# Handshake between the query/key bf16 split and its spill to DRAM, with the schedule constants tidied

A Trainium2 kernel in raw Bass, reviewed for correctness before it was run.

## The reference

~~~python
import numpy as np
import jax
import jax.numpy as jnp
def _softmax(x, axis=-1):
    return jax.nn.softmax(x, axis=axis)
def _gelu(x):
    return jax.nn.gelu(x, approximate=True)
def _silu(x):
    return jax.nn.silu(x)
def _sigmoid(x):
    return jax.nn.sigmoid(x)
def _layernorm(x, axis=-1, eps=1e-05):
    m = jnp.mean(x, axis=axis, keepdims=True)
    v = jnp.var(x, axis=axis, keepdims=True)
    return (x - m) / jnp.sqrt(v + eps)
def _scatter_add(tgt, idx, src, axis=0):
    return tgt.at[idx].add(src)
def _segment_sum(src, seg, n):
    return jax.ops.segment_sum(src, seg, n)
kernel_name = 'mk_seq_postln_d1_jaxref_r8_38d937'
def setup_inputs(seed: int=0):
    np.random.seed(seed)
    _w = jnp.asarray
    def _L0_attn_setup():
        import jax, jax.numpy as jnp
        import numpy as np
        B, T, D_IN, D_STATE = (4, 512, 128, 256)
        key = jax.random.key(seed)
        k_u, k_wi, k_wo = jax.random.split(key, 3)
        u = jax.random.normal(k_u, (B, T, D_IN), dtype=jnp.float32)
        W_in = jax.random.normal(k_wi, (D_STATE, D_IN), dtype=jnp.float32) / np.sqrt(D_IN)
        W_out = jax.random.normal(k_wo, (D_IN, D_STATE), dtype=jnp.float32) / np.sqrt(D_STATE)
        log_lambda = jnp.ones((D_STATE,), dtype=jnp.float32) * 2.0
        D = jnp.ones((D_IN,), dtype=jnp.float32) * 0.1
        return {'u': u, 'W_in': W_in, 'log_lambda': log_lambda, 'W_out': W_out, 'D': D}
    _L0_attn_in = _L0_attn_setup()
    def _L0_ffn_setup():
        import jax, jax.numpy as jnp
        import numpy as np
        DIM = 128
        NQ = 16
        NKV = 4
        HD = DIM // NQ
        HID = 256
        E = 8
        B, S = (1, 128)
        EPS = 1e-06
        def rmsnorm(x, w):
            ms = jnp.mean(x * x, axis=-1, keepdims=True)
            return w * (x * jax.lax.rsqrt(ms + EPS))
        def rope_tables(seq_len, head_dim):
            inv_freq = 1.0 / 10000.0 ** (jnp.arange(0, head_dim, 2, dtype=jnp.float32) / head_dim)
            t = jnp.arange(seq_len, dtype=jnp.float32)
            freqs = jnp.einsum('i,j->ij', t, inv_freq)
            return (jnp.cos(freqs), jnp.sin(freqs))
        def apply_rope(x, cos, sin):
            c = cos[None, :, None, :]
            s = sin[None, :, None, :]
            half = x.shape[-1] // 2
            x1, x2 = (x[..., :half], x[..., half:])
            return jnp.concatenate([x1 * c - x2 * s, x1 * s + x2 * c], axis=-1)
        def _forward(x, ln1_w, ln2_w, Wq, bq, Wk, bk, Wv, bv, qn_w, kn_w, Wg, bg, Wo, bo, Wr, br, W1, b1, W2, b2):
            batch, seq, _ = x.shape
            cos, sin = rope_tables(seq, HD)
            h = rmsnorm(x, ln1_w)
            q = (h @ Wq + bq).reshape(batch, seq, NQ, HD)
            k = (h @ Wk + bk).reshape(batch, seq, NKV, HD)
            v = (h @ Wv + bv).reshape(batch, seq, NKV, HD)
            q = rmsnorm(apply_rope(q, cos, sin), qn_w)
            k = rmsnorm(apply_rope(k, cos, sin), kn_w)
            rep = NQ // NKV
            k = jnp.repeat(k, rep, axis=2)
            v = jnp.repeat(v, rep, axis=2)
            scores = jnp.einsum('bthd,bshd->bhts', q, k) / np.sqrt(HD)
            causal = jnp.tril(jnp.ones((seq, seq), dtype=bool))
            scores = jnp.where(causal[None, None], scores, -jnp.inf)
            attn = jax.nn.softmax(scores, axis=-1)
            out = jnp.einsum('bhts,bshd->bthd', attn, v)
            gate = jax.nn.sigmoid(out @ Wg + bg)
            out = (out * gate).reshape(batch, seq, DIM)
            x = x + out @ Wo + bo
            h2 = rmsnorm(x, ln2_w)
            logits = h2 @ Wr + br
            top1 = jnp.argmax(logits, axis=-1).reshape(-1)
            xt = h2.reshape(-1, DIM)
            u = jnp.einsum('td,edf->tef', xt, W1) + b1
            u1, u2 = (u[..., :HID], u[..., HID:])
            act = u1 * jax.nn.sigmoid(u2)
            y_all = jnp.einsum('teh,ehd->ted', act, W2) + b2
            y = jnp.take_along_axis(y_all, top1[:, None, None], axis=1)[:, 0, :]
            return x + y.reshape(batch, seq, DIM)
        key = jax.random.key(seed)
        ks = jax.random.split(key, 20)
        sc = lambda fan_in: 1.0 / np.sqrt(fan_in)
        d = {}
        d['x'] = jax.random.normal(ks[0], (B, S, DIM), dtype=jnp.float32)
        d['ln1_w'] = jnp.ones((DIM,), jnp.float32)
        d['ln2_w'] = jnp.ones((DIM,), jnp.float32)
        d['Wq'] = jax.random.normal(ks[1], (DIM, DIM), jnp.float32) * sc(DIM)
        d['bq'] = jnp.zeros((DIM,), jnp.float32)
        d['Wk'] = jax.random.normal(ks[2], (DIM, HD * NKV), jnp.float32) * sc(DIM)
        d['bk'] = jnp.zeros((HD * NKV,), jnp.float32)
        d['Wv'] = jax.random.normal(ks[3], (DIM, HD * NKV), jnp.float32) * sc(DIM)
        d['bv'] = jnp.zeros((HD * NKV,), jnp.float32)
        d['qn_w'] = jnp.ones((HD,), jnp.float32)
        d['kn_w'] = jnp.ones((HD,), jnp.float32)
        d['Wg'] = jax.random.normal(ks[4], (HD, HD), jnp.float32) * sc(HD)
        d['bg'] = jnp.zeros((HD,), jnp.float32)
        d['Wo'] = jax.random.normal(ks[5], (DIM, DIM), jnp.float32) * sc(DIM)
        d['bo'] = jnp.zeros((DIM,), jnp.float32)
        d['Wr'] = jax.random.normal(ks[6], (DIM, E), jnp.float32) * sc(DIM)
        d['br'] = jnp.zeros((E,), jnp.float32)
        d['W1'] = jax.random.normal(ks[7], (E, DIM, 2 * HID), jnp.float32) * sc(DIM)
        d['b1'] = jnp.zeros((E, 2 * HID), jnp.float32)
        d['W2'] = jax.random.normal(ks[8], (E, HID, DIM), jnp.float32) * sc(HID)
        d['b2'] = jnp.zeros((E, DIM), jnp.float32)
        return d
    _L0_ffn_in = _L0_ffn_setup()
    _d = {'L0_attn_u': _L0_attn_in['u'], 'L0_attn_W_in': _L0_attn_in['W_in'], 'L0_attn_log_lambda': _L0_attn_in['log_lambda'], 'L0_attn_W_out': _L0_attn_in['W_out'], 'L0_attn_D': _L0_attn_in['D'], 'L0_ffn_ln1_w': _L0_ffn_in['ln1_w'], 'L0_ffn_ln2_w': _L0_ffn_in['ln2_w'], 'L0_ffn_Wq': _L0_ffn_in['Wq'], 'L0_ffn_bq': _L0_ffn_in['bq'], 'L0_ffn_Wk': _L0_ffn_in['Wk'], 'L0_ffn_bk': _L0_ffn_in['bk'], 'L0_ffn_Wv': _L0_ffn_in['Wv'], 'L0_ffn_bv': _L0_ffn_in['bv'], 'L0_ffn_qn_w': _L0_ffn_in['qn_w'], 'L0_ffn_kn_w': _L0_ffn_in['kn_w'], 'L0_ffn_Wg': _L0_ffn_in['Wg'], 'L0_ffn_bg': _L0_ffn_in['bg'], 'L0_ffn_Wo': _L0_ffn_in['Wo'], 'L0_ffn_bo': _L0_ffn_in['bo'], 'L0_ffn_Wr': _L0_ffn_in['Wr'], 'L0_ffn_br': _L0_ffn_in['br'], 'L0_ffn_W1': _L0_ffn_in['W1'], 'L0_ffn_b1': _L0_ffn_in['b1'], 'L0_ffn_W2': _L0_ffn_in['W2'], 'L0_ffn_b2': _L0_ffn_in['b2']}
    _x0 = _d['L0_attn_u']
    _d['L0_attn_u'] = jax.random.normal(jax.random.fold_in(jax.random.key(seed), 1), (4, 1024, 128), dtype=_x0.dtype)
    del _x0
    return _d
def reference(L0_attn_u, L0_attn_W_in, L0_attn_log_lambda, L0_attn_W_out, L0_attn_D, L0_ffn_ln1_w, L0_ffn_ln2_w, L0_ffn_Wq, L0_ffn_bq, L0_ffn_Wk, L0_ffn_bk, L0_ffn_Wv, L0_ffn_bv, L0_ffn_qn_w, L0_ffn_kn_w, L0_ffn_Wg, L0_ffn_bg, L0_ffn_Wo, L0_ffn_bo, L0_ffn_Wr, L0_ffn_br, L0_ffn_W1, L0_ffn_b1, L0_ffn_W2, L0_ffn_b2):
    def _L0_attn_ref(u, W_in, log_lambda, W_out, D):
        import jax, jax.numpy as jnp
        import numpy as np
        B, T, D_IN, D_STATE = (4, 512, 128, 256)
        lam = jax.nn.sigmoid(log_lambda)
        u_proj = jnp.einsum('btd,sd->bts', u, W_in)
        def step(x, up_t):
            x = lam * x + (1.0 - lam) * up_t
            return (x, x)
        x0 = jnp.zeros((u.shape[0], W_in.shape[0]), dtype=u.dtype)
        _, xs = jax.lax.scan(step, x0, jnp.swapaxes(u_proj, 0, 1))
        xs = jnp.swapaxes(xs, 0, 1)
        y = jnp.einsum('bts,ds->btd', xs, W_out) + u * D
        return y
    def _L0_ffn_ref(x, ln1_w, ln2_w, Wq, bq, Wk, bk, Wv, bv, qn_w, kn_w, Wg, bg, Wo, bo, Wr, br, W1, b1, W2, b2):
        import jax, jax.numpy as jnp
        import numpy as np
        DIM = 128
        NQ = 16
        NKV = 4
        HD = DIM // NQ
        HID = 256
        E = 8
        B, S = (1, 128)
        EPS = 1e-06
        def rmsnorm(x, w):
            ms = jnp.mean(x * x, axis=-1, keepdims=True)
            return w * (x * jax.lax.rsqrt(ms + EPS))
        def rope_tables(seq_len, head_dim):
            inv_freq = 1.0 / 10000.0 ** (jnp.arange(0, head_dim, 2, dtype=jnp.float32) / head_dim)
            t = jnp.arange(seq_len, dtype=jnp.float32)
            freqs = jnp.einsum('i,j->ij', t, inv_freq)
            return (jnp.cos(freqs), jnp.sin(freqs))
        def apply_rope(x, cos, sin):
            c = cos[None, :, None, :]
            s = sin[None, :, None, :]
            half = x.shape[-1] // 2
            x1, x2 = (x[..., :half], x[..., half:])
            return jnp.concatenate([x1 * c - x2 * s, x1 * s + x2 * c], axis=-1)
        def _forward(x, ln1_w, ln2_w, Wq, bq, Wk, bk, Wv, bv, qn_w, kn_w, Wg, bg, Wo, bo, Wr, br, W1, b1, W2, b2):
            batch, seq, _ = x.shape
            cos, sin = rope_tables(seq, HD)
            h = rmsnorm(x, ln1_w)
            q = (h @ Wq + bq).reshape(batch, seq, NQ, HD)
            k = (h @ Wk + bk).reshape(batch, seq, NKV, HD)
            v = (h @ Wv + bv).reshape(batch, seq, NKV, HD)
            q = rmsnorm(apply_rope(q, cos, sin), qn_w)
            k = rmsnorm(apply_rope(k, cos, sin), kn_w)
            rep = NQ // NKV
            k = jnp.repeat(k, rep, axis=2)
            v = jnp.repeat(v, rep, axis=2)
            scores = jnp.einsum('bthd,bshd->bhts', q, k) / np.sqrt(HD)
            causal = jnp.tril(jnp.ones((seq, seq), dtype=bool))
            scores = jnp.where(causal[None, None], scores, -jnp.inf)
            attn = jax.nn.softmax(scores, axis=-1)
            out = jnp.einsum('bhts,bshd->bthd', attn, v)
            gate = jax.nn.sigmoid(out @ Wg + bg)
            out = (out * gate).reshape(batch, seq, DIM)
            x = x + out @ Wo + bo
            h2 = rmsnorm(x, ln2_w)
            logits = h2 @ Wr + br
            top1 = jnp.argmax(logits, axis=-1).reshape(-1)
            xt = h2.reshape(-1, DIM)
            u = jnp.einsum('td,edf->tef', xt, W1) + b1
            u1, u2 = (u[..., :HID], u[..., HID:])
            act = u1 * jax.nn.sigmoid(u2)
            y_all = jnp.einsum('teh,ehd->ted', act, W2) + b2
            y = jnp.take_along_axis(y_all, top1[:, None, None], axis=1)[:, 0, :]
            return x + y.reshape(batch, seq, DIM)
        return _forward(x, ln1_w, ln2_w, Wq, bq, Wk, bk, Wv, bv, qn_w, kn_w, Wg, bg, Wo, bo, Wr, br, W1, b1, W2, b2)
    x = L0_attn_u
    x = _layernorm(x + _L0_attn_ref(x, L0_attn_W_in, L0_attn_log_lambda, L0_attn_W_out, L0_attn_D), axis=-1)
    x = _layernorm(x + _L0_ffn_ref(x, L0_ffn_ln1_w, L0_ffn_ln2_w, L0_ffn_Wq, L0_ffn_bq, L0_ffn_Wk, L0_ffn_bk, L0_ffn_Wv, L0_ffn_bv, L0_ffn_qn_w, L0_ffn_kn_w, L0_ffn_Wg, L0_ffn_bg, L0_ffn_Wo, L0_ffn_bo, L0_ffn_Wr, L0_ffn_br, L0_ffn_W1, L0_ffn_b1, L0_ffn_W2, L0_ffn_b2), axis=-1)
    return x
_drawn_inputs = setup_inputs
def setup_inputs(seed=0):
    import zlib
    import numpy as np
    out = dict(_drawn_inputs(seed))
    spreads = {'L0_attn_log_lambda': (2.0, 0.2),
     'L0_attn_D': (0.10000000149011612, 0.2),
     'L0_ffn_ln1_w': (1.0, 0.2),
     'L0_ffn_ln2_w': (1.0, 0.2),
     'L0_ffn_bq': (0.0, 0.1),
     'L0_ffn_bk': (0.0, 0.303),
     'L0_ffn_bv': (0.0, 0.1),
     'L0_ffn_qn_w': (1.0, 0.2),
     'L0_ffn_kn_w': (1.0, 0.2),
     'L0_ffn_bg': (0.0, 0.309),
     'L0_ffn_bo': (0.0, 0.1),
     'L0_ffn_br': (0.0, 0.1),
     'L0_ffn_b1': (0.0, 0.285),
     'L0_ffn_b2': (0.0, 0.1)}
    factors = {}
    for name, (base, spread) in spreads.items():
        noise = np.random.default_rng([zlib.crc32(name.encode()), seed]).standard_normal(out[name].shape)
        drawn = base * np.exp(spread * noise) if base else spread * noise
        out[name] = jnp.asarray(drawn.astype(out[name].dtype))
    for name, factor in factors.items():
        out[name] = (out[name] * factor).astype(out[name].dtype)
    return out
~~~

## The kernel before

This version passed the check below.

Parts that the change does not touch are left out, as marked.

~~~python
from contextlib import ExitStack
import numpy as np
import concourse.bass as bass
from concourse import mybir
F32 = mybir.dt.float32
BF16 = mybir.dt.bfloat16
I32 = mybir.dt.int32
ALU = mybir.AluOpType
ACT = mybir.ActivationFunctionType
AX_X = mybir.AxisListType.X
P = 128
B, T, D = 4, 1024, 128
STATE = 256
SH = STATE // P
NQ, NKV, HD = 16, 4, 8
GH = NQ // NKV
QW, KW = NQ * HD, NKV * HD
HID, E = 256, 8
LN_EPS, RMS_EPS = 1e-5, 1e-6
CH = 512
NC = T // CH
TQ = CH // P
NT = T // P
CHUNKS = B * NC
RSQRT_MAGIC = float(0x5F3759DF)
SHIFT_FROM = 60.0
PARTS = 3
TERMS = PARTS * PARTS
RH = 2 * HD
RCOLS = GH * RH + GH
TOKENS = B * T
REGION = TOKENS + P
SPARE = E * REGION
FULL = TOKENS // P
TILES = TOKENS // P + E
RING = 8
GROUP = 4
PAIR = 2
ROW = 2 * D + 4
BIAS = 2 * HID + D
assert TILES % RING == 0
SPARE_BASE = SPARE - FULL * P
ENTRIES = TILES + 2
ROWS = SPARE_BASE + ENTRIES * P
def attention_units():
    units, subs = [], []
    for c in range(NC):
        for g in range(NKV):
            last = TQ * (c + 1) - 1
            for i in range(last + 1):
                width = CH - P * max(0, i - TQ * c)
                unit = dict(g=g, c=c, i=i, w=width, diag=i >= TQ * c, first=i == 0, last=i == last, subs=[],
                            out=c * NKV + g)
                heads = [(0, 1), (2, 3)] if width > CH // 2 else [(0, 1, 2, 3)]
                for hs in heads:
                    unit["subs"].append(len(subs))
                    subs.append((len(units), hs))
                units.append(unit)
    n = 0
    for u in units:
        u["masks_before"] = n
        n += u["diag"]
    return units, subs
UNITS, SUBS = attention_units()
NU, NS, NM = len(UNITS), len(SUBS), sum(u["diag"] for u in UNITS)
NO = NC * NKV
LAST = {(u["c"], u["g"]): n for n, u in enumerate(UNITS) if u["last"]}
PROBS = 3
assert NU % PROBS == 0 and NS % 2 == 0 and NO % 2 == 0
RUNS = {"A0": (1, 0), "A1": (1, 1), "C1": (-1, 1), "C0": (0, 0), "P1": (0, 1)}
BANKLESS = ("gate", "scatter0", "scatter1", "scatter2", "scatter3")
AT_A = dict(up0=0, up1=1, z=11, x1T=34, qkv01=38, qkv23=39, qT=66, kT=68)
AT_C = dict(row0=5, row1=7, row2=9, row3=11, gate=35, ogT=37, proj=45, h2T=83, logits=87, rank=96,
            scatter0=98, scatter1=98.5, scatter2=99, scatter3=99.5)
AT_A1 = AT_A | dict(up0=0)
AT_C0 = AT_C | dict(row0=5)
AT_P1 = dict(qkv01=0, qkv23=1, qT=20, kT=21)
AT_A0 = dict(up0=25, up1=26, z=34, x1T=50, qkv01=54, qkv23=55, qT=78, kT=80)
def unit_time(unit):
    return len(unit["subs"]) * 0.19 + GH * unit["w"] * 0.833e-3
def plan(first_half, second_half):
    total, now = sum(unit_time(u) for u in UNITS), 0.0
    start = []
    for unit in UNITS:
        start.append(now / total * 200)
        now += unit_time(unit)
    pieces = []
    for half, runs in enumerate((first_half, second_half)):
        for run, at in runs:
            pieces += [(100 * half + t, run, name) for name, t in at.items()]
    pieces.sort(key=lambda x: x[0])
    steps, u = [[] for _ in UNITS], 0
    for t, run, name in pieces:
        while u + 1 < NU and (start[u] < t or sum(n not in BANKLESS for _, n in steps[u]) >= 2
                              or (run[0] == "C" and any(r == run for r, _ in steps[u]) and u < NU - 1)):
            u += 1
        steps[u].append((run, name))
    return steps
FIRST = dict(w_in=STATE, log_lam=SH, d_col=1, ln1_col=1, qn_col=1, kn_col=1, idm=P)
SECOND = dict(w_out=SH * D, w_qkv=QW + 2 * KW, b_qkv=QW + 2 * KW, cos_t=NT * HD, sin_t=NT * HD)
LATE = dict(mix=RCOLS, w_o=D, bo_b=D, w_r=E, br_b=E, rank8=E, ones_sq=P, before=P, region_of=E, tile_steps=FULL,
            bg_b=NQ * HD, norm_rows=2 * HD, ln2_col=1, token_no=B * NT + TILES, tile_no=ENTRIES, expert_no=E)
A0, A1, C0, C1 = ("A0", AT_A), ("A1", AT_A1), ("C0", AT_C0), ("C1", AT_C)
PLANS = {"first": plan((("P1", AT_P1), ("A0", AT_A0)), (A1, C0)), "steady": plan((A0, C1), (A1, C0)), "last": plan((C1,), (C0,))}
UPS = ("up0", "up1")
PRO = [("A0", n) for n in UPS] + [("A1", n) for n in UPS] + [("A0", n) for n in ("z", "x1T", "qkv01", "qkv23", "qT", "kT")] \
    + [("A1", "z"), ("A1", "x1T")]
EPI = [("C1", n) for n in AT_C]
def number(pieces):
    return {p: j for j, p in enumerate([p for p in pieces if p[1] not in BANKLESS])}
FILLS = {"before": number(PRO), "after": number(EPI), **{k: number(sum(v, [])) for k, v in PLANS.items()}}
N_FIRST = len(FILLS["before"])
N_STEADY = len(FILLS["steady"])
N_OFF = N_FIRST + len(FILLS["first"]) - N_STEADY
assert N_STEADY % 2 == 0
def fillings(kind, b, run):
    where = fillings("before", -1, "A1") if run == "P1" else {}
    for (r, name), j in FILLS[kind].items():
        if r != run:
            continue
        if kind in ("before", "first"):
            n = j + (N_FIRST if kind == "first" else 0)
            where[name] = n % 2, n // 2
        else:
# ... lines 125 to 129 left out
def block_kernel(nc, uT, first_in, second_in, late_in, W1, b1, W2, b2, out):
    with ExitStack() as ctx:
        def sb(name, shape, dt=F32):
            return ctx.enter_context(nc.sbuf_tensor(name, shape, dt))
        def sem(name):
            return ctx.enter_context(nc.semaphore(name))
        def fields(name, columns):
            whole = sb(name, [P, sum(columns.values())])
            views, at = {}, 0
            for field, n in columns.items():
# ... lines 140 to 162 left out
        w_1 = sb("w_1", [P, E, 2 * HID])
        bias = sb("bias", [PARTS, E, BIAS], BF16)
        ones_bf = sb("ones_bf", [PARTS, P], BF16)
        zero_rows = sb("zero_rows", [P, ROW])
        w_2 = sb("w_2", [P, E, 2, D])
        u_sb = sb("u_sb", [P, NC, CH])
        xs = sb("xs", [P, NC, SH, CH])
        stats = sb("stats", [P, TQ, 6])
        mv = sb("mv", [P, TQ, 2])
# ... lines 172 to 187 left out
        v_next = sb("v_next", [P, NT, KW])
        q_parts = sb("q_parts", [P, PARTS, T], BF16)
        k_parts = sb("k_parts", [KW, PARTS, T], BF16)
        resid = sb("resid", [P, B * NT, D])
        q_spill = nc.dram_tensor("q_spill", (NC, PARTS, HD, NQ, CH), BF16, kind="Internal").ap()
        k_spill = nc.dram_tensor("k_spill", (NC, NKV, PARTS, HD, CH), BF16, kind="Internal").ap()
        qT = sb("qT", [P, NC, NQ, CH], BF16)
        kT = sb("kT", [P, NKV, T], BF16)
        v_pad = sb("v_pad", [P, NT, NKV, 32])
# ... lines 197 to 199 left out
        bias_in, bias_rest = early[:, 0:BIAS], early[:, BIAS:2 * BIAS]
        bias_split = early[:, 2 * BIAS:2 * BIAS + PARTS * BIAS // 2].bitcast(BF16).rearrange("e (p x) -> e p x", p=PARTS)
        r_den = sb("r_den", [P, TQ, NQ])
        o_n = sb("o_n", [P, TQ, NQ, HD])
# ... lines 204 to 222 left out
        xs_rows = nc.dram_tensor("xs_rows", (ROWS, ROW), F32, kind="Internal").ap()
# ... lines 224 to 252 left out
        S2 = [ctx.enter_context(nc.psum_tensor(f"scores{i}", [P, 2, CH], F32)) for i in range(2)]
        O = [ctx.enter_context(nc.psum_tensor(f"outputs{i}", [P, CH], F32)) for i in range(2)]
        M = [ctx.enter_context(nc.psum_tensor(f"misc{i}", [P, CH], F32)) for i in range(2)]
        PX, PU, PH, PY = M, [S2[0][:, i, :] for i in range(2)], [S2[1][:, i, :] for i in range(2)], O
        first_loaded = sem("first_loaded")
        second_loaded = sem("second_loaded")
        lam_ready = sem("lam_ready")
        u_loaded = [sem(f"u_loaded{c}") for c in range(NC)]
        late_loaded = sem("late_loaded")
        w_scaled = sem("w_scaled")
# ... lines 263 to 270 left out
        dve_held = sem("dve_held")
        sp_held = sem("sp_held")
        qkn_ready = sem("qkn_ready")
        x1_kept = sem("x1_kept")
        parts_ready = sem("parts_ready")
        x2_kept = sem("x2_kept")
        v_kept = sem("v_kept")
        v_copied = sem("v_copied")
        first_v1_copied = sem("first_v1_copied")
        spilled = [sem(f"spilled{c}") for c in range(NC)]
        stacked = [[sem(f"stacked{c}_{g}") for g in range(NKV)] for c in range(NC)]
        scores_ready = sem("scores_ready")
        scores_read = sem("scores_read")
# ... lines 284 to 325 left out
            for e in experts:
                r = eng.value_load(fill_row[0:1, e:e + 1], min_val=0, max_val=ROWS - P)
                eng.dma_start(xs_rows[bass.ds(r, P), :], zero_rows[:]).then_inc(filled, 16)
        def over_tiles(eng, step):
            for j in range(RING):
                step(j, j, 0)
            with eng.Fori(1, TILES // RING) as it:
                for j in range(RING):
                    step(it * RING + j, j, it)
        LATE_DMAS = 5
        block = ctx.enter_context(nc.Block())
        SPILL = 16 * 2 * PARTS
        STACK = 16 * (PARTS + 1)
        @block.sync
        def _(sp):
            def load_u(b, c, later=0):
                sp.dma_start(u_sb[:, c, :], uT[later:][b, :, CH * c:CH * c + CH]).then_inc(u_loaded[c], 16)
            def spill(b, c, later=0):
                span = slice(CH * c, CH * c + CH)
                for g in range(NKV):
                    sp.wait_ge(stacked[c][g], b * STACK + later * STACK)
                sp.sem_inc(sp_held, 1)
                for p in range(PARTS):
                    sp.wait_ge(parts_ready, b * (NC * PARTS) + ((later * NC + c) * PARTS + p + 1))
                    sp.sem_inc(sp_held, 1)
                    sp.dma_start(q_spill[c, p].rearrange("d h t -> h d t"), q_parts[:, p, span]).then_inc(spilled[c], 16)
                    sp.dma_start(k_spill[c, :, p], k_parts[:, p, span]).then_inc(spilled[c], 16)
            def stack(b, c, g, later=0):
                span = slice(CH * c, CH * c + CH)
                if later:
                    sp.wait_ge(scores_ready, b * NS + (UNITS[LAST[NC - 1, g]]["subs"][-1] + 1))
                sp.wait_ge(spilled[c], b * SPILL + (later * SPILL + SPILL))
                for p in range(PARTS):
                    src = q_spill[c, p:p + 1, :, GH * g:GH * g + GH, :].rearrange("a d h t -> a d (h t)")
                    sp.dma_start(qT[HD * PARTS * p:HD * PARTS * (p + 1), c, GH * g:GH * g + GH, :],
                                 src.to_broadcast([PARTS, HD, GH * CH])).then_inc(stacked[c][g], 16)
                src = k_spill[c, g:g + 1].rearrange("a p d t -> a (p d) t")
                sp.dma_start(kT[0:HD * TERMS, g, span], src.to_broadcast([PARTS, PARTS * HD, CH])).then_inc(stacked[c][g], 16)
            def body(b, prefetch):
                if prefetch:
                    sp.wait_ge(x1_kept, b * NC + 3)
                    sp.sem_inc(sp_held, 1)
                    load_u(b, 0, 2)
                spill(b, 0, 1)
                stack(b, 0, 0, 1)
                if prefetch:
                    sp.wait_ge(x1_kept, b * NC + 4)
                    sp.sem_inc(sp_held, 1)
                    load_u(b, 1, 2)
                stack(b, 0, 1, 1)
# ... lines 376 to 380 left out
            sp.dma_start(first[:], first_in).then_inc(first_loaded, 16)
            for c in range(NC):
                load_u(0, c)
            for dst, src in ((late, late_in), (bias_in[:, 0:2 * HID], b1), (bias_in[:, 2 * HID:], b2),
# ... lines 385 to 417 left out
        def _(pool):
            state = dict(n=0, b=None, per=0)
            def link(ins):
                ins.then_inc(pool_step, 1)
                state["n"] += 1
                pool.wait_ge(pool_step, state["n"] if state["b"] is None else state["b"] * state["per"] + state["n"])
            def hold():
                pool.sem_inc(pool_held, 1)
            def piece(kind, at, run, name):
                L = fillings(kind, at, run)
                b, c = at + RUNS[run][0], RUNS[run][1]
                cc = b * NC + c
                span = slice(CH * c, CH * c + CH)
                if name == "qkv23":
# ... lines 432 to 436 left out
                elif name == "h2T":
                    pool.wait_ge(h2_ready, cc + 1)
                    hold()
                    tiles = resid[:, bass.ds(b * NT + TQ * c, TQ), :]
                    nc.gpsimd.tensor_tensor(last_resid, tiles, x2[:], ALU.add).then_inc(x2_kept, 1)
                elif name.startswith("scatter"):
                    q = int(name[-1])
                    if q == 0:
                        pool.wait_ge(slot_ready, cc + 1)
                        pool.wait_ge(x2_kept, cc + 1)
                        hold()
                    nc.gpsimd.indirect_dma_start(
                        xs_rows, bass.IndirectOffsetOnAxis(ap=slot[:, q:q + 1], axis=0),
                        routed[:, q, :], None).then_inc(scattered, 16)
            def copy_v(b, g):
                pool.wait_ge(v_kept, b * NC + NC)
                if not (isinstance(b, int) and b == 0):
                    pool.wait_ge(probs_used, (b - 1) * NU + LAST[NC - 1, g] + 1 + PROBS)
                hold()
                nc.gpsimd.tensor_copy(v_pad[:, :, g, 0:HD], v_next[:, :, HD * g:HD * g + HD]).then_inc(v_copied, 1)
# ... lines 457 to 461 left out
            def mask(b, u):
                if not UNITS[u]["diag"]:
                    return
                pool.wait_ge(scores_read, b * NS + UNITS[u]["subs"][-1] + 1 + 2)
                pr = probs[:, u % PROBS, :, 0:P]
                hold()
                nc.gpsimd.affine_select(out=pr, in_=pr, pattern=[[0, GH], [1, P]], compare_op=ALU.is_ge,
                                        fill=0.0, base=0, channel_multiplier=-1).then_inc(probs_masked, 1)
            def body(kind, b):
                for u in range(NU):
# ... lines 472 to 475 left out
                    if u == 2 and kind != "first":
                        copy_v(b, NKV - 1)
                    if u == LAST[NC - 1, NKV - 2] + 2 and kind != "last":
                        for g in range(NKV - 1):
                            copy_v(b + 1, g)
# ... lines 481 to 505 left out
            over_tiles(pool, store)
        @block.scalar
        def _(act):
            act.dma_start(second[:], second_in).then_inc(second_loaded, 16)
            act.wait_ge(first_loaded, 16)
            act.sem_inc(scores_read, 2)
            nc.scalar.activation(lam[:], log_lam[:], ACT.Exp, scale=-1.0).then_inc(exp_neg, 1)
            act.wait_ge(lam_ready, 1)
            def piece(kind, at, run, name):
                L = fillings(kind, at, run)
                b, c = at + RUNS[run][0], RUNS[run][1]
                cc = b * NC + c
                if name in ("up0", "up1"):
                    k = int(name[-1])
                    filled_bank(act, L[name])
                    nc.scalar.activation(xs[:, c, k, :], M[L[name][0]][:], ACT.Copy,
                                         scale=one_minus_lam[:, k:k + 1]).then_inc(misc_read[L[name][0]], 1)
                elif name == "x1T":
                    filled_bank(act, L[name])
                    nc.scalar.activation(x1T[:], M[L[name][0]][:], ACT.Copy).then_inc(misc_read[L[name][0]], 1)
                elif name == "qT":
                    act.wait_ge(parts_ready, cc * PARTS)
                    filled_bank(act, L[name])
                    nc.scalar.activation(q_scaled[:], M[L[name][0]][:], ACT.Copy, scale=qn_col[:]).then_inc(misc_read[L[name][0]], 1)
                elif name == "kT":
                    filled_bank(act, L[name])
                    nc.scalar.activation(k_scaled[:], M[L[name][0]][0:KW, :], ACT.Copy,
                                         scale=kn_col[:]).then_inc(misc_read[L[name][0]], 1)
                elif name == "gate":
                    act.wait_ge(gate_ready, cc + 1)
                    g = gate[:].rearrange("p q h d -> p (q h d)")
                    nc.scalar.activation(g, g, ACT.Tanh, scale=0.5).then_inc(gate_tanh, 1)
                elif name == "ogT":
                    filled_bank(act, L[name])
                    nc.scalar.activation(ogT[:], M[L[name][0]][:], ACT.Copy).then_inc(misc_read[L[name][0]], 1)
                elif name == "h2T":
                    filled_bank(act, L[name])
                    nc.scalar.activation(h2T[:], M[L[name][0]][:], ACT.Copy).then_inc(misc_read[L[name][0]], 1)
            def exps(b, u):
                w = UNITS[u]["w"]
                act.wait_ge(probs_used, b * NU + u + 1)
                for n in UNITS[u]["subs"]:
                    hs = SUBS[n][1]
                    act.wait_ge(scores_ready, b * NS + n + 1)
                    dst = probs[:, u % PROBS, hs[0]:hs[-1] + 1, 0:w]
                    two = S2[n % 2]
# ... lines 552 to 570 left out
            def keep_outputs(b, u):
                unit = UNITS[u]
                if unit["last"]:
                    act.wait_ge(probs_used, b * NU + u + 1 + PROBS)
                    nc.scalar.activation(oT[:, unit["g"], CH * unit["c"]:CH * unit["c"] + CH], O[unit["out"] % 2][:],
                                         ACT.Copy).then_inc(o_read, 1)
            for run, name in PRO:
                if (run, name) == ("A1", "x1T"):
                    act.wait_ge(bias_split_ready, 1)
                    for p in range(PARTS):
                        act.dma_start(bias[p:p + 1, :, :], bias_split[:, p, :]).then_inc(bias_ready, 16)
                piece("before", -1, run, name)
            act.wait_ge(late_ready, 1)
            act.wait_ge(bias_ready, 16 * PARTS)
            exps(0, 0)
            body("first", 0)
            with act.Fori(1, B - 1) as b:
                body("steady", b)
            body("last", B - 1)
# ... lines 590 to 592 left out
            def tile_step(k, j, it):
                i = j % 2
                act.wait_ge(up_ready, k + 1)
                need(act, hid_ready, k - 1)
                nc.scalar.activation(sig[:, i, :], PU[i][:, HID:], ACT.Sigmoid).then_inc(sig_ready, 1)
                if not isinstance(k, int) or k >= 1:
                    turned(k - 1, (j - 1) % 2)
                turn_at(k + 2, j % 2)
            def turned(k, i):
                act.wait_ge(hid_turned, k + 1)
                need(act, y_ready, k - 1)
                nc.scalar.activation(hidT[:, i, :], PH[i][:, 0:HID], ACT.Copy).then_inc(hidT_ready, 1)
            def turn_at(k, i):
                need(act, up_ready, k - 1)
                act.wait_ge(x_turned, k + 1)
                nc.scalar.activation(xT[:, i, :], PX[i][:, 0:P], ACT.Copy).then_inc(xT_ready, 1)
            fill(act, range(1, E, 2))
            act.wait_ge(table_ready, 1)
            turn_at(0, 0)
            turn_at(1, 1)
            over_tiles(act, tile_step)
            turned(TILES - 1, (TILES - 1) % 2)
        @block.vector
        def _(dve):
            v = nc.vector
            state = dict(n=0, b=None, per=0)
            def link(ins):
                ins.then_inc(dve_step, 1)
# ... lines 621 to 628 left out
            def newton(y, x, tmp):
                link(v.scalar_tensor_tensor(tmp, y, -0.5, y, ALU.mult, ALU.mult))
                link(v.tensor_tensor(tmp, tmp, x, ALU.mult))
                link(v.scalar_tensor_tensor(y, tmp, 1.5, y, ALU.add, ALU.mult))
            dve.sem_inc(o_read, 2)
            dve.sem_inc(out_ready, RING // PAIR)
            v.memset(ones_bf[:], 1.0)
            v.memset(seen[:], 0.0)
# ... lines 637 to 658 left out
            def stage_a(L, b, c, name):
                cc = b * NC + c
                if name in ("up0", "up1"):
                    k = int(name[-1])
                    if c:
                        dve.wait_ge(scan_done, cc * SH + (k + 1 - SH))
                    read_bank(dve, L[name])
                    v.tensor_tensor_scan(xs[:, c, k, :], lam[:, k:k + 1].to_broadcast([P, CH]), xs[:, c, k, :],
                                         0.0 if c == 0 else xs[:, c - 1, k, CH - 1:CH],
                                         ALU.mult, ALU.add).then_inc(scan_done, 1)
                elif name == "z":
# ... lines 670 to 673 left out
                    link(ins)
                    dve.sem_inc(dve_held, 1)
                    for q in range(TQ):
                        ins = v.bn_aggr(mv[:, q, :], stats[:, q, :])
# ... lines 678 to 680 left out
                    rsqrt(ln_rs[:], ln_arg[:], ln_tmp[:])
                    dve.wait_ge(x1_kept, cc)
                    for q in range(TQ):
                        ins = v.tensor_scalar(x1[:, q, :], z[:, P * q:P * q + P], mv[:, q, 0:1], ln_rs[:, q:q + 1],
# ... lines 685 to 687 left out
                    link(v.tensor_tensor(r1[:], r1[:], ln_rs[:, TQ:], ALU.mult))
                    v.tensor_copy(resid[:, bass.ds(b * NT + TQ * c, TQ), :], x1[:]).then_inc(x1_kept, 1)
                elif name in ("qkv01", "qkv23"):
                    q0, w3, m = int(name[3]), QW + 2 * KW, M[L[name][0]]
                    dve.wait_ge(v_kept, cc)
                    filled_bank(dve, L[name])
                    for q in (q0, q0 + 1):
                        ins = v.scalar_tensor_tensor(qkv[:, q, :], m[:, w3 * (q - q0):w3 * (q - q0) + w3],
                                                     r1[:, q:q + 1], b_qkv[:], ALU.mult, ALU.add)
                    ins.then_inc(misc_read[L[name][0]], 1)
                    if name == "qkv23":
                        rope_and_norm(L, b, c)
                elif name == "kT":
                    span = slice(CH * c, CH * c + CH)
                    read_bank(dve, L["qT"])
                    read_bank(dve, L["kT"])
                    dve.wait_ge(spilled[c], b * SPILL)
                    both = ((q_scaled, q_parts), (k_scaled, k_parts))
                    for p in range(PARTS - 1):
                        for x, parts in both:
                            ins = v.tensor_copy(parts[:, p, span], x[:])
                        ins.then_inc(parts_ready, 1)
                        dve.wait_ge(parts_ready, cc * PARTS + p + 1)
                        for x, parts in both:
                            dst = x[:] if p < PARTS - 2 else parts[:, PARTS - 1, span]
                            ins = v.tensor_tensor(dst, x[:], parts[:, p, span], ALU.subtract)
                        if p < PARTS - 2:
                            link(ins)
                    ins.then_inc(parts_ready, 1)
            def rope_and_norm(L, b, c):
                read_bank(dve, L["qkv01"])
                read_bank(dve, L["qkv23"])
                head = [P, TQ, NQ + NKV, HD]
                by_head = lambda ap: ap.rearrange("p q (h d) -> p q h d", d=HD)
                qk, ra, rb = by_head(qkv[:, :, 0:QW + KW]), by_head(rot_a[:]), by_head(rot_b[:])
                cos = cos_t[:, TQ * c:TQ * c + TQ, :].unsqueeze(2).to_broadcast(head)
                sin = sin_t[:, TQ * c:TQ * c + TQ, :].unsqueeze(2).to_broadcast(head)
                v.tensor_tensor(ra, qk, cos, ALU.mult)
                v.tensor_tensor(rb[:, :, :, 0:4], qk[:, :, :, 4:8], sin[:, :, :, 0:4], ALU.mult)
                link(v.tensor_tensor(rb[:, :, :, 4:8], qk[:, :, :, 0:4], sin[:, :, :, 4:8], ALU.mult))
                link(v.tensor_tensor(rot_a[:], rot_a[:], rot_b[:], ALU.add))
                link(v.tensor_tensor(rot_b[:], rot_a[:], rot_a[:], ALU.mult))
                link(v.tensor_reduce(hs_arg[:], rot_b[:].rearrange("p q (h d) -> p (q h) d", d=HD), AX_X, ALU.add))
                link(v.tensor_scalar(hs_arg[:], hs_arg[:], 1.0 / HD, RMS_EPS, ALU.mult, ALU.add))
# ... lines 732 to 736 left out
            def stage_c(L, b, c, name):
                cc = b * NC + c
                g = gate[:].rearrange("p q h d -> p q (h d)")
                if name in ("row0", "row1", "row2", "row3"):
                    q, bank = int(name[-1]), L[name][0]
                    m = M[bank][:, 0:NKV * RCOLS].rearrange("p (g x) -> p g x", x=RCOLS)
# ... lines 743 to 755 left out
                elif name == "gate":
                    dve.wait_ge(gate_tanh, cc + 1)
                    v.scalar_tensor_tensor(og[:], g, 1.0, o_n[:].rearrange("p q h d -> p q (h d)"),
                                           ALU.add, ALU.mult).then_inc(og_ready, 1)
                elif name == "proj":
                    tiles = bass.ds(b * NT + TQ * c, TQ)
                    dve.wait_ge(x1_kept, cc + 1)
                    dve.wait_ge(x2_kept, cc)
                    filled_bank(dve, L[name])
                    v.tensor_tensor(x2[:], M[L[name][0]][:].rearrange("p (q d) -> p q d", d=D), resid[:, tiles, :],
# ... lines 766 to 771 left out
                    rsqrt(r2[:], r2_arg[:], r2_tmp[:])
                    dve.wait_ge(scattered, cc * (16 * TQ))
                    v.tensor_tensor(h2, x2[:], r2[:].unsqueeze(2).to_broadcast([P, TQ, D]),
                                    ALU.mult).then_inc(h2_ready, 1)
# ... lines 776 to 793 left out
                elif name == "rank":
# ... lines 795 to 799 left out
                    link(v.tensor_reduce(slot_s[:], slot_f[:], AX_X, ALU.add))
                    dve.wait_ge(scattered, cc * (16 * TQ))
                    dve.sem_inc(dve_held, 1)
                    v.tensor_copy(slot[:], slot_s[:]).then_inc(slot_ready, 1)
            def piece(kind, at, run, name):
                L = fillings(kind, at, run)
# ... lines 806 to 814 left out
            for run, name in PRO:
                if (run, name) == ("A1", "z"):
                    late_constants()
                piece("before", -1, run, name)
            body("first", 0)
            base = state["n"]
            with dve.Fori(1, B - 1) as b:
                state.update(n=base - DVE_STEPS, b=b, per=DVE_STEPS)
                body("steady", b)
                assert state["n"] == base, state["n"] - base
# ... lines 825 to 938 left out
        def _(pe):
# ... lines 940 to 943 left out
            def stage_a(L, b, c, name):
# ... lines 945 to 951 left out
                elif name == "z":
                    pe.wait_ge(scan_done, cc * SH + SH)
                    free_bank(pe, L[name])
                    for q in range(TQ):
# ... lines 956 to 971 left out
                elif name == "qT":
                    pe.wait_ge(qkn_ready, cc + 1)
                    free_bank(pe, L[name])
                    turn_tiles(m, qn).then_inc(full, 1)
# ... lines 976 to 978 left out
            def stage_c(L, b, c, name):
# ... lines 980 to 989 left out
                elif name == "ogT":
                    pe.wait_ge(og_ready, cc + 1)
                    free_bank(pe, L[name])
                    turn_tiles(m, og).then_inc(full, 1)
# ... lines 994 to 999 left out
                elif name == "h2T":
                    pe.wait_ge(h2_ready, cc + 1)
                    free_bank(pe, L[name])
                    turn_tiles(m, h2).then_inc(full, 1)
# ... lines 1004 to 1009 left out
                elif name == "rank":
                    pe.wait_ge(route_ready, cc + 1)
                    free_bank(pe, L[name])
                    rank = m[:, 0:TQ * E]
                    mm(rank, before[:], onehot[:].rearrange("p q e -> p (q e)"), start=True, stop=False)
                    mm(rank, ones_sq[:], seen[:, 0:TQ, :].rearrange("p q e -> p (q e)"), start=False, stop=True).then_inc(full, 1)
            def piece(kind, at, run, name):
                if name in BANKLESS:
                    return
                L = fillings(kind, at, run)
# ... lines 1020 to 1024 left out
            def score(b, n):
                u, hs = SUBS[n]
                unit = UNITS[u]
                w, g, c = unit["w"], unit["g"], unit["c"]
                key = kT[:, g, P * unit["i"]:P * unit["i"] + P]
                if unit["first"]:
                    pe.wait_ge(stacked[c][g], b * STACK + STACK)
                pe.wait_ge(scores_read, b * NS + n + 1)
# ... lines 1033 to 1039 left out
            def weigh(b, u):
                unit = UNITS[u]
                w, g, c = unit["w"], unit["g"], unit["c"]
                if unit["first"]:
                    pe.wait_ge(o_read, b * NO + unit["out"] + 1)
                    if c == 0:
                        pe.wait_ge(v_copied, b * NKV + g + 1)
                    elif isinstance(b, int) and b == 0:
                        pe.wait_ge(first_v1_copied, 1)
                if unit["diag"]:
                    pe.wait_ge(probs_masked, b * NM + unit["masks_before"] + 1)
                else:
                    pe.wait_ge(scores_read, b * NS + unit["subs"][-1] + 1 + 2)
                for j in range(GH):
                    ins = mm(O[unit["out"] % 2][32 * j:32 * j + 32, CH - w:CH], v_pad[:, unit["i"], g, :], probs[:, u % PROBS, j, 0:w],
                             start=unit["first"], stop=unit["last"], tile_position=(0, 32 * j))
                ins.then_inc(probs_used, 1)
            def body(kind, b):
                for u in range(NU):
                    nb, nu = (b, u + 1) if u + 1 < NU else (b + 1, 0)
                    ahead = UNITS[nu]["subs"] if u + 1 < NU or kind != "last" else []
                    for n in ahead[:1]:
                        score(nb, n)
# ... lines 1063 to 1070 left out
            for run, name in PRO:
                if (run, name) == ("A0", "z"):
                    pe.wait_ge(w_scaled, 1)
                piece("before", -1, run, name)
            pe.wait_ge(late_ready, 1)
            for n in UNITS[0]["subs"]:
                score(0, n)
            body("first", 0)
# ... lines 1079 to 1109 left out
            def round_of_tiles(k0, it):
                peeled = isinstance(k0, int)
                experts = {0: expert(k0)}
                for j in range(RING):
                    k = k0 + j
                    up(k, j, experts[j])
                    if j + 1 < RING:
                        experts[j + 1] = expert(k + 1)
                    if not peeled or k >= 1:
                        turn_hidden(k - 1, (j - 1) % RING)
                    if not peeled and j < 2:
                        experts[j - 2] = expert(k - 2)
                    if not peeled or k >= 2:
                        down(k - 2, (j - 2) % RING, experts[j - 2])
                    turn(k + 2, (j + 2) % RING, it + (j + 2) // RING)
            pe.wait_ge(bias_ready, 16 * PARTS)
            pe.wait_ge(table_ready, 1)
            turn(0, 0, 0)
            turn(1, 1, 0)
            round_of_tiles(0, 0)
            with pe.Fori(1, TILES // RING) as it:
                round_of_tiles(it * RING, it)
            last = [expert(TILES - 2), expert(TILES - 1)]
            turn_hidden(TILES - 1, (TILES - 1) % RING)
            for k in (TILES - 2, TILES - 1):
                down(k, k % RING, last[k - (TILES - 2)])
DVE_STEPS = 120
NORM_OPS = 16
TILE_STEPS = 2 * (NORM_OPS - 2)
_ORDER = ["uT", "first", "second", "late", "W1", "b1", "W2", "b2"]
def shape_constants():
    inv_freq = (np.float32(1.0) / np.float32(10000.0) ** (np.arange(0, HD, 2, dtype=np.float32) / np.float32(HD))).astype(np.float32)
    ang = np.arange(T, dtype=np.float32)[:, None] * inv_freq[None, :]
    c, s = np.cos(ang).astype(np.float32), np.sin(ang).astype(np.float32)
    by_tile = lambda a: a.reshape(NT, P, HD).transpose(1, 0, 2)
    tables = {"idm": np.eye(P), "cos_t": by_tile(np.concatenate([c, c], 1)), "sin_t": by_tile(np.concatenate([-s, s], 1)),
            "rank8": np.arange(E, 0, -1), "ones_sq": np.ones((P, P)), "before": np.triu(np.ones((P, P)), 1),
            "region_of": np.arange(E) * REGION, "tile_steps": np.arange(FULL), "tile_no": np.arange(ENTRIES),
            "expert_no": np.arange(E), "token_no": 1 + np.arange(P)[:, None] + P * np.arange(B * NT + TILES)}
    return {k: x.astype(np.float32) for k, x in tables.items()}
def kernel(**inputs):
    import concourse.bacc as bacc
    from concourse.bass_utils import run_bass_kernel_spmd
    a = {k.replace("L0_attn_", "").replace("L0_ffn_", ""): np.asarray(x) for k, x in inputs.items()}
    gate_mix = np.zeros((P, RCOLS), np.float32)
    for j in range(GH):
        gate_mix[32 * j:32 * j + HD, RH * j:RH * j + HD] = np.diag(np.full(HD, 0.5, np.float32))
        gate_mix[32 * j:32 * j + HD, RH * j + HD:RH * j + RH] = a["Wg"]
# ... lines 1158 to 1160 left out
    parts = {"w_in": a["W_in"].T, "log_lam": by_half(a["log_lambda"]), "d_col": column(a["D"]), "ln1_col": column(a["ln1_w"]),
             "qn_col": column(np.tile(a["qn_w"], NQ)), "kn_col": column(np.tile(a["kn_w"], NQ)),
             "w_out": by_half(a["W_out"].T), "w_qkv": np.concatenate([a["Wq"], a["Wk"], a["Wv"]], 1),
             "b_qkv": np.concatenate([a["bq"], a["bk"], a["bv"]]), "mix": gate_mix, "w_o": a["Wo"], "bo_b": a["bo"],
             "w_r": a["Wr"], "br_b": a["br"], "bg_b": np.tile(a["bg"], NQ), "norm_rows": np.concatenate([a["qn_w"], a["kn_w"]]),
# ... lines 1166 to 1175 left out
    for name in _ORDER:
        x = np.ascontiguousarray(arrays[name])
        feed[f"in_{name}"] = x
        args.append(nc.dram_tensor(f"in_{name}", x.shape, mybir.dt.from_np(x.dtype), kind="ExternalInput").ap())
    out = nc.dram_tensor("out", (1 + TOKENS + TILES * P, D), F32, kind="ExternalOutput").ap()
# ... lines 1181 to 1185 left out
~~~

## The change

The split of scaled queries and keys into three bf16 parts now signals `parts_ready` once per chunk instead of once per part. The Vector engine orders its own copy and subtract steps with `link`, and the sync queue waits once before issuing three query spills and then three key spills. `DVE_STEPS` and the waits on `parts_ready` are rescaled to the new counts. Two schedule dictionaries that equalled their base are dropped, and `unit_time` is renamed.

~~~diff
--- before.py
+++ after.py
@@ -71,20 +71,18 @@
 BANKLESS = ("gate", "scatter0", "scatter1", "scatter2", "scatter3")
 AT_A = dict(up0=0, up1=1, z=11, x1T=34, qkv01=38, qkv23=39, qT=66, kT=68)
 AT_C = dict(row0=5, row1=7, row2=9, row3=11, gate=35, ogT=37, proj=45, h2T=83, logits=87, rank=96,
             scatter0=98, scatter1=98.5, scatter2=99, scatter3=99.5)
-AT_A1 = AT_A | dict(up0=0)
-AT_C0 = AT_C | dict(row0=5)
 AT_P1 = dict(qkv01=0, qkv23=1, qT=20, kT=21)
 AT_A0 = dict(up0=25, up1=26, z=34, x1T=50, qkv01=54, qkv23=55, qT=78, kT=80)
-def unit_time(unit):
+def unit_work(unit):
     return len(unit["subs"]) * 0.19 + GH * unit["w"] * 0.833e-3
 def plan(first_half, second_half):
-    total, now = sum(unit_time(u) for u in UNITS), 0.0
+    total, now = sum(unit_work(u) for u in UNITS), 0.0
     start = []
     for unit in UNITS:
         start.append(now / total * 200)
-        now += unit_time(unit)
+        now += unit_work(unit)
     pieces = []
     for half, runs in enumerate((first_half, second_half)):
         for run, at in runs:
             pieces += [(100 * half + t, run, name) for name, t in at.items()]
@@ -99,9 +97,9 @@
 FIRST = dict(w_in=STATE, log_lam=SH, d_col=1, ln1_col=1, qn_col=1, kn_col=1, idm=P)
 SECOND = dict(w_out=SH * D, w_qkv=QW + 2 * KW, b_qkv=QW + 2 * KW, cos_t=NT * HD, sin_t=NT * HD)
 LATE = dict(mix=RCOLS, w_o=D, bo_b=D, w_r=E, br_b=E, rank8=E, ones_sq=P, before=P, region_of=E, tile_steps=FULL,
             bg_b=NQ * HD, norm_rows=2 * HD, ln2_col=1, token_no=B * NT + TILES, tile_no=ENTRIES, expert_no=E)
-A0, A1, C0, C1 = ("A0", AT_A), ("A1", AT_A1), ("C0", AT_C0), ("C1", AT_C)
+A0, A1, C0, C1 = ("A0", AT_A), ("A1", AT_A), ("C0", AT_C), ("C1", AT_C)
 PLANS = {"first": plan((("P1", AT_P1), ("A0", AT_A0)), (A1, C0)), "steady": plan((A0, C1), (A1, C0)), "last": plan((C1,), (C0,))}
 UPS = ("up0", "up1")
 PRO = [("A0", n) for n in UPS] + [("A1", n) for n in UPS] + [("A0", n) for n in ("z", "x1T", "qkv01", "qkv23", "qT", "kT")] \
     + [("A1", "z"), ("A1", "x1T")]
@@ -343,13 +341,12 @@
             def spill(b, c, later=0):
                 span = slice(CH * c, CH * c + CH)
                 for g in range(NKV):
                     sp.wait_ge(stacked[c][g], b * STACK + later * STACK)
-                sp.sem_inc(sp_held, 1)
+                sp.wait_ge(parts_ready, b * NC + (later * NC + c + 1))
                 for p in range(PARTS):
-                    sp.wait_ge(parts_ready, b * (NC * PARTS) + ((later * NC + c) * PARTS + p + 1))
-                    sp.sem_inc(sp_held, 1)
                     sp.dma_start(q_spill[c, p].rearrange("d h t -> h d t"), q_parts[:, p, span]).then_inc(spilled[c], 16)
+                for p in range(PARTS):
                     sp.dma_start(k_spill[c, :, p], k_parts[:, p, span]).then_inc(spilled[c], 16)
             def stack(b, c, g, later=0):
                 span = slice(CH * c, CH * c + CH)
                 if later:
@@ -523,9 +520,9 @@
                 elif name == "x1T":
                     filled_bank(act, L[name])
                     nc.scalar.activation(x1T[:], M[L[name][0]][:], ACT.Copy).then_inc(misc_read[L[name][0]], 1)
                 elif name == "qT":
-                    act.wait_ge(parts_ready, cc * PARTS)
+                    act.wait_ge(parts_ready, cc)
                     filled_bank(act, L[name])
                     nc.scalar.activation(q_scaled[:], M[L[name][0]][:], ACT.Copy, scale=qn_col[:]).then_inc(misc_read[L[name][0]], 1)
                 elif name == "kT":
                     filled_bank(act, L[name])
@@ -705,10 +702,9 @@
                     both = ((q_scaled, q_parts), (k_scaled, k_parts))
                     for p in range(PARTS - 1):
                         for x, parts in both:
                             ins = v.tensor_copy(parts[:, p, span], x[:])
-                        ins.then_inc(parts_ready, 1)
-                        dve.wait_ge(parts_ready, cc * PARTS + p + 1)
+                        link(ins)
                         for x, parts in both:
                             dst = x[:] if p < PARTS - 2 else parts[:, PARTS - 1, span]
                             ins = v.tensor_tensor(dst, x[:], parts[:, p, span], ALU.subtract)
                         if p < PARTS - 2:
@@ -1132,9 +1128,9 @@
             last = [expert(TILES - 2), expert(TILES - 1)]
             turn_hidden(TILES - 1, (TILES - 1) % RING)
             for k in (TILES - 2, TILES - 1):
                 down(k, k % RING, last[k - (TILES - 2)])
-DVE_STEPS = 120
+DVE_STEPS = 124
 NORM_OPS = 16
 TILE_STEPS = 2 * (NORM_OPS - 2)
 _ORDER = ["uT", "first", "second", "late", "W1", "b1", "W2", "b2"]
 def shape_constants():
~~~

## The check

The check is the build for the chip, then a run in the instruction-level simulator with its race detector on. The run must end, and the outputs must be finite and agree with the reference within bounds. The ways it can end:

A. it passes
B. a data race: two accesses to the same memory (SBUF, PSUM or DRAM) that nothing orders, a PSUM bank conflict among them
C. a semaphore race: a wait that different increments can meet, or an increment or clear that is not ordered with a wait and can change what the wait sees
D. deadlock or hang: instructions wait on each other for ever, whether the build finds the cycle, the simulator stops, or the run times out
E. NaN or inf turns up in an output or on the way
F. wrong values: finite, but they differ from the reference by more than the check allows
G. a read of memory that was never written or still holds another tile's data, or an access out of bounds
H. the build refuses the kernel: no space, an operand or instruction that the hardware rules do not allow, or a check of the builder such as low-precision accumulation
I. the chip stops the program with an error

## The review, before the run

**`parts_ready` counts.** The only visible increment left is the final `ins.then_inc(parts_ready, 1)`, one per `kT` piece. The Vector engine runs these pieces with `cc` = 0 in the prologue, 1 (`P1`) and 2, 3 in the first body, then 2b+2 and 2b+3 in the loop. That makes 8 increments, in `cc` order.
- `spill` waits for `b * NC + (later * NC + c + 1)`, which is `cc + 1` for batch b+later. This matches.
- ScalarE's `qT` waits for `cc`, meaning every earlier chunk has been split, before it overwrites `q_scaled`. `k_scaled` is overwritten later in the same stream (`qT` precedes `kT` in every table), so the same wait covers it.
- All increments come from one in-order engine, so no foreign increment can satisfy a wait.

**Order inside the split.** The Trainium skill's "VectorE: DVE Perf Modes" page warns that a same-engine read after write still needs a semaphore, so the replaced wait matters.
- For p=0 the two copies are followed by `link(ins)`. The subtracts into `x[:]` then follow, and the existing `link(ins)` under `if p < PARTS - 2`.
- For p=1 there are two copies, a `link`, and the subtracts into part 2. `ins` is then the key subtract, which carries `parts_ready`.
- Parts 0 and 1 are complete before that last subtract starts. The query instruction of each pair is covered by the key instruction behind it, as in the passing version.

**`DVE_STEPS`.** Each `kT` gains two links (p=0 and p=1). The steady plan holds `A0` and `A1`, so two `kT` pieces and four more links: 120 + 4 = 124. `assert state["n"] == base` checks this at build. Loop waits are `b * per + n` with n starting at `base - DVE_STEPS`, so at b=1 the first one is base + 1, and each trip adds 124.

**`q_parts` and `k_parts` reuse.** The Vector engine still waits `spilled[c], b * SPILL` before writing a span. SPILL = 16·2·3 = 96, and the two new loops still issue six DMAs at 16 each. `stack` waits for the full 96, so putting the key DMAs after the query DMAs changes nothing observable.

**`q_spill` and `k_spill` reuse.** The four `stacked[c][g]` waits still precede every write. STACK = 64 is three query DMAs plus one key DMA.

**Deadlock.** The sync queue now starts part 0 only after part 2 is done. The split of parts 1 and 2 never waits for the current chunk's spill, only for earlier batches, so no cycle appears. The old queue had to pass all three parts before moving on too.

**Removed `sp_held` increments.** No shown line waits on `sp_held`. Five waits now stand directly before a DMA. `stack` already puts two register-valued waits directly before `sp.dma_start`, and PE's `weigh` puts up to three before a matmul, so the pattern builds without a spacer. Waits run in program order on the queue, so their ordering effect is kept.

**Schedule constants.** `AT_A | dict(up0=0)` equals `AT_A`, whose `up0` is already 0. `AT_C | dict(row0=5)` equals `AT_C`. Plans, bank fillings and parities are therefore unchanged. Every visible use of `unit_time`, `AT_A1` and `AT_C0` was updated.

**Numerics, shapes and initial contents.** The arithmetic, dtypes, access patterns and number of parts are the same. No tile or PSUM bank gains a new reader or writer.

**Least trusted place.** The `parts_ready` protocol as a whole deserves the least trust. A hidden wait still scaled by `PARTS` would starve, since the total falls from 24 to 8. The prologue of the sync queue and part of the Pool code are not shown. The consumers the data flow needs, the spill and the reuse of the scaled tiles, are both visible and both rescaled. The second doubt is whether the builder tolerates five waits ahead of one DMA.

Chances: A 0.89, B 0.03, C 0.02, D 0.03, E 0.003, F 0.01, G 0.004, H 0.01, I 0.003.

Forecast: A.

## The result

The version passed the check.

## Which parts matter

Each of these was run through the same check:

- the change without its part at lines 347 to 352 (from `sp.sem_inc(sp_held, 1)`) of the kernel before: deadlocked ("DeadlockException: Deadlock detected! / simulate(): machine quiescent with 9 timeline(s) still parked — deadlock: /   core 0 I-1503: parked on SemWait { wait: SyncWait { sync_type: semaphore, id: 136, ant_name: Some("scores_ready"), wait_mode: sem_ge_imm, wait_value: Some(1), wait_reg: None }, receive_overhead_ns: 8 }")
- the change without its part at lines 527 to 527 (from `act.wait_ge(parts_ready, cc * PARTS)`) of the kernel before: deadlocked ("DeadlockException: Deadlock detected! / simulate(): machine quiescent with 9 timeline(s) still parked — deadlock: /   core 0 I-101: parked on SemWait { wait: SyncWait { sync_type: semaphore, id: 121, ant_name: Some("parts_ready"), wait_mode: sem_ge_imm, wait_value: Some(2), wait_reg: None }, receive_overhead_ns: 0 }")
- the change without its part at lines 709 to 1136 (from `ins.then_inc(parts_ready, 1)`) of the kernel before: failed with a data race ("RaceCondition: Single-core race (core 0) / WRITE(q_parts) without proper synchronization with prior op READ(q_parts) that updates spilled0 to 32, but this WRITE only waited on spilled0 >= 0. The prior op is SDMA packets on HWDGE queue of SP (qSPDynamicHW) engines 0,1,2,3,4,5,6,7,8,9,10,11,12,13,14,15 (#10 on engine 0). / Prior Instruction I-69 :  SP DMACopy out=[dt.bfloat16@q_spill_set+65536:[[512, 16], [8192, 8], [1, 512]]] in=[dt.bfloat16@q_parts_set+1024:[[3072, 128], [1, 1], [1, 512]]] queue=qSPDynamicHW mode=Copy oob_is_err=True cce_op=AluOpType.byp")

## Why

The change replaces three `parts_ready` increments per chunk with one, and three places have to agree on that count: the Vector engine's split, the sync queue's spill and ScalarE's `qT`. Each left-out run puts one of them back to the old count, and each fails. Only one parked wait is printed per deadlock. The rest of each chain below is read from the code; the body of `read_bank` is not shown, and the sync prologue is partly left out.

**Spill.** `sp.wait_ge(parts_ready, b * NC + (later * NC + c + 1))` is the chunk index plus one. With the old lines restored, chunk 0 of batch 0 waits for 1, then 2, then 3, while its split now supplies one increment.
- The second increment must come from chunk 1's split (`P1`), which runs inside `body("first", 0)`.
- In PE's code, `score(0, n)` comes before that body, and it waits for `stacked[0][0]` to reach 64. That count needs the spill to finish.
- In ScalarE's code, `exps(0, 0)` also comes before its body, and its first wait on `scores_ready`, after a wait on `probs_used`, is for 1. That matches the printed wait.

So ScalarE waits for PE, PE for the stack, the stack for the spill, and the spill for work that lies behind PE's wait.

**`qT`.** `act.wait_ge(parts_ready, cc)` keeps `q_scaled` alive until the previous chunk has been split. With `cc * PARTS` restored, `cc` = 0 passes, but `cc` = 1 waits for 3 when only 1 is available. The second increment is made in chunk 1's `kT`, after `read_bank(dve, L["qT"])`, and so behind the activation that ScalarE is holding back. The printed wait is for 2, which is what `spill` computes for batch 0, chunk 1. It is a victim downstream of that cycle.

**Split.** The two subtracts of step p=1 are the last writes, and their `then_inc(parts_ready, 1)` is the chunk's only increment. Restoring the per-part increments fails in the other direction: `parts_ready` reaches 1 when only part 0 is done, and the new spill then issues all three query DMAs.
- The race message names `q_spill_set+65536` and `q_parts_set+1024`. One part of `q_spill` is 8·16·512 = 65536 elements and one part of `q_parts` is 1024 columns, so this is part 1 of chunk 0.
- `spilled0` = 32 is the second DMA in the new order, queries first.
- The unordered write had waited only on `spilled0 >= 0`, which is `dve.wait_ge(spilled[c], b * SPILL)` at b = 0.

The DMA could therefore read part 1 before `v.tensor_copy(parts[:, p, span], x[:])` had finished writing it.

**Order on the Vector engine.** `link(ins)` now stands between the copies and the subtracts that read them. It adds two steps per `kT`, and the steady body has two `kT` pieces, so 120 becomes 124. `assert state["n"] == base` ran at build and held. The link removed altogether, or 120 kept beside the new links: not run.

**Reuse.** Six DMAs of 16 still make `SPILL` = 96, and `stack` waits for the whole sum, so the new DMA order hides no partial count. The four `stacked` waits still precede the DRAM writes.

**What is not settled.** The `sp_held` removal and the DMA reordering were never run apart from the wait change; the pass shows only that they are accepted together. Dropping `AT_A1` and `AT_C0` is an identity by reading. The change's effect on speed is not shown.

## On a chip

The spill relies on the key subtract's increment also covering the query subtract issued just before it on the Vector engine. The simulator accepted this, but nothing shown measures it for a DMA reader on silicon. That the stack waits for the full 96 rather than a part agrees with the Trainium skill's "DMA: Bandwidth & Descriptors" page, which says only the full increment means that all data has landed.

## The review in hindsight

The forecast was right. The deciding step was following `parts_ready` from its one remaining increment to both consumers: "`cc + 1` for batch b+later" for the spill and `cc` for ScalarE. The left-out runs confirm that these lines matter, and the review named this protocol as its least trusted place.

There is one small gap. The stated danger was only starvation, "since the total falls from 24 to 8". The third run shows the opposite danger. A leftover per-part increment meets the single wait early, and the query DMA of part 1 races with its copy. The remark that "no foreign increment can satisfy a wait" does not cover this case, since the early increment would come from the right engine. The review's count of one increment per chunk does close it, though it never says why an extra one would be harmful.

The 120 + 4 arithmetic, the reading of 96 and 64, and the view that five waits before a DMA would build all agree with the pass.

## What to carry to other kernels

When a change alters how often a semaphore is incremented, list every producer and every consumer and recompute each wait with numbers for the first few trips. Test both directions: a consumer left on the larger old count can deadlock, as two runs show, and a producer left on the finer old count can release its reader early and give a data race, as the third shows. In a deadlock report, the printed wait may be a victim well downstream, so match its value to a formula in the code before blaming it.
